# A change to a kernel

A Trainium2 kernel in raw Bass. Each change is traced through the code before it is run; then its result is given, and at the end why.

## The kernel

This version passes the check below. Parts that the changes do not touch are left out, as marked.

~~~python
from contextlib import ExitStack
from concourse.bass import DynSlice
class Steps:
    def __init__(self, eng, sem):
        self.eng, self.sem, self.base, self.count = eng, sem, 0, 0
    def done(self, instruction):
        instruction.then_inc(self.sem, 1)
        self.count += 1
    def settle(self):
        self.eng.wait_ge(self.sem, self.base + self.count)
    def mark(self):
        return self.base + self.count
# ... lines 13 to 18 left out
def gps_layer(nc, x, src, dst, edge_weight, gnn_W, gnn_b, mix_Wq, mix_Wkv, mix_Wproj, mix_bproj,
# ... lines 20 to 26 left out
    P = 128
    N, C = x.shape
    E = src.shape[0]
    KC = C // P
    NB = -(-N // P)
    LAST = N - (NB - 1) * P
    PAIRS = NB // 2
# ... lines 34 to 37 left out
    NG = -(-E // P)
    GC = 21
    K = -(-NG // GC)
    NGP = K * GC
# ... lines 42 to 47 left out
    STEP = 3
    M = K // STEP
# ... lines 50 to 52 left out
    G8 = 8
    PER = R // G8
# ... lines 55 to 57 left out
    assert NB * 2 * (G8 - 1) + CG <= SLOTS and K % STEP == 0 and NCOL >= NGP and M % 5 == 0 and TAIL_REST
    SET, SETS, RING = 4, 4, 8
    TT = -(-((NG * P + NB * (P - 1)) // P) // SET) * SET
    RSEG = -(-TT // P)
    TC = RSEG * P
    LIST = 1 << (TC * P // G8 + SLOTS // G8 - 1).bit_length()
    PART_MAX = 4
    TSETS = TT // SET
    CONTEXT_SETS, MIX_SETS = 3, 5
    CONTEXT_FIRST = RING
# ... lines 68 to 74 stand in the diff
    SP_SPAN, SP_SET = 16, 27
    ACT_SPAN, ACT_SET = 20, 37
    SP_FETCHED = (TSETS - 1 - SP_SET) // SP_SPAN + 1
# ... lines 78 to 81 left out
    assert len(fetched_of) == SP_FETCHED + ACT_FETCHED and max(fetched_of) < TSETS
# ... lines 83 to 85 left out
    TURNS = PAIRS // TURN
# ... lines 87 to 90 left out
    CR = C + 4
    BT = C + KH + 4
    UX = [(4 * n * P + EXPERTS * (2 * P - 1)) // (2 * P) for n in HALF_PAIRS]
# ... lines 94 to 98 left out
    assert (ROUTED + UNIT_RING + 3) % 4 == 0
    assert PAIRS % TURN == 0 and max(UX) <= P and UXS % 4 == 0 and UX[0] % 4 == 1 and KH == 4
    assert KC * HID == KH * C and NB % 4 == 2 and KC == 2 and 4 * C == 1024 and HID == 512
    h_table = nc.dram_tensor("h_table", (NB * P, C), F32, kind="Internal").ap()
    xt_dram = nc.dram_tensor("xt_dram", (PAIRS, P, KC * 2 * P), F32, kind="Internal").ap()
    lists = nc.dram_tensor("lists", (G8 * LIST, G8 * PIECES), BF16, kind="Internal").ap()
    block_dram = nc.dram_tensor("block_dram", (NCOL * P,), BF16, kind="Internal").ap()
    xtile_dram = nc.dram_tensor("xtile_dram", (2, 2, P), I32, kind="Internal").ap()
    x_sorted = [nc.dram_tensor(f"x_sorted{i}", (UX[i] * 2 * P, CR), F32, kind="Internal").ap() for i in range(2)]
    with ExitStack() as whole:
        def sem(name):
            return whole.enter_context(nc.semaphore(name))
        def sb(name, shape, dtype, scope=whole):
            return scope.enter_context(nc.sbuf_tensor(name, shape, dtype))
# ... lines 113 to 116 left out
        rstd = sb("rstd", [P, NB], F32)
        stats = sb("stats", [P, TB, 6], F32)
        turn_stats = sb("turn_stats", [P, TB, 2], F32)
# ... lines 120 to 125 stand in the diff
        block_g = sb("block_g", [P, NCOL, 2], BF16, sorting)
        counts = sb("counts", [P, K, GC, 2], F32, sorting)
        place_f = sb("place_f", [P, K, GC, 2], F32, sorting)
        place_i = sb("place_i", [P, K, GC, 2], I32, sorting)
        place_bf = sb("place_bf", [P, K, GC, 2, 2], BF16, sorting)
        run_n = sb("run_n", [P, 3, K], F32, sorting)
        run_i = sb("run_i", [P, 4, K], I32, sorting)
        run_f = sb("run_f", [P, 9, K], F32, sorting)
        spill_at = sb("spill_at", [P, -(-K // 4), 4], F32, sorting)
        is_block = sb("is_block", [P, 1], F32, sorting)
        first_q = sb("first_q", [P, K, PER, 2], BF16, sorting)
        jump_bf = sb("jump_bf", [P, K, 4], BF16, sorting)
        tiles_i = sb("tiles_i", [P, 1], I32, sorting)
        dest_i = sb("dest_i", [P, K, PER], I32, sorting)
# ... lines 140 to 142 left out
        blank_rows = sb("blank_rows", [P, 2, 2, CR], F32, sorting)
# ... lines 144 to 151 left out
        pos_i = sb("pos_i", [P, 3, GS], I32, sorting)
        pos_f = sb("pos_f", [P, GS], F32, sorting)
# ... lines 154 to 159 stand in the diff
        row_sq = sb("row_sq", [P, NB], F32, sorting)
        row_scale = sb("row_scale", [P, NB], F32, sorting)
# ... lines 162 to 180 left out
        sorting.close()
        acc = sb("acc", [P, NB, CR], F32)
# ... lines 183 to 193 stand in the diff
        records = sb("records", [P, TC, 3], I32, early)
        tile_row = sb("tile_row", [1, TC], I32, early)
        w_cat = sb("w_cat", [P, KC, 3 * C], F32, early)
# ... lines 197 to 203 stand in the diff
        fetched = sb("fetched", [P, 2, 2, C], F32, early)
        fetch_f = sb("fetch_f", [P, FETCHED], F32, early)
        fetch_row = sb("fetch_row", [FETCHED, P], I32, early)
        inputs = ExitStack()
        read_back = sb("read_back", [P, 2, G8, P * PIECES], BF16, inputs)
        joined = sb("joined", [P, 2, P, PIECES], BF16, inputs)
        found = sb("found", [P, TC, 2], I32, inputs)
# ... lines 211 to 213 left out
        mix_w = sb("mix_w", [P, KC, C], F32, early)
        ksum = sb("ksum", [P, KC, P], F32, early)
        ctx_t = sb("ctx_t", [P, KC, P], F32, early)
        ctx = sb("ctx", [P, KC, P], F32, early)
        xt_in = sb("xt_in", [P, 2, KC, 2 * P], F32, early)
        x_in = sb("x_in", [P, 2, 2, C], F32, early)
        exp_kq = sb("exp_kq", [P, 2 * C], F32, early)
        relu_kq = sb("relu_kq", [P, 2 * C], F32, early)
        act_kq = sb("act_kq", [P, 2 * C], F32, early)
        v_sb = sb("v_sb", [P, 2, KC, P + 2], F32, early)
        early.close()
# ... lines 225 to 258 left out
        bank = [whole.enter_context(nc.psum_tensor(f"bank{i}", [P, 512], F32)) for i in range(8)]
# ... lines 260 to 262 left out
        s_dve = sem("s_dve")
        s_act = sem("s_act")
# ... lines 265 to 270 stand in the diff
        s_x_pair = [sem(f"s_x_pair{i}") for i in range(4)]
        s_wload = sem("s_wload")
        s_zeroed = sem("s_zeroed")
        s_blank = sem("s_blank")
# ... lines 275 to 290 left out
        s_looked = sem("s_looked")
        s_found = sem("s_found")
        s_dest = sem("s_dest")
        s_hot_w = sem("s_hot_w")
# ... lines 295 to 297 left out
        s_late = sem("s_late")
        s_read_back = [sem(f"s_read_back{i}") for i in range(2)]
        s_join_psum = sem("s_join_psum")
        s_joined = sem("s_joined")
# ... lines 302 to 305 left out
        s_tile_psum = sem("s_tile_psum")
        s_tile_row = sem("s_tile_row")
        s_wt_psum = sem("s_wt_psum")
        s_wt = sem("s_wt")
# ... lines 310 to 314 left out
        s_proj = sem("s_proj")
# ... lines 316 to 340 left out
        s_acc_made = sem("s_acc_made")
# ... lines 342 to 373 left out
        fx_end, hid_n = 2 * UNIT_RING * CR, 2 * KH * 2 * P
        fx = acc[:, 0:2 * UNIT_RING, :].rearrange("p (s j) c -> p s j c", j=2)
        hid_t = acc_flat[:, fx_end:fx_end + hid_n].rearrange("p (s k n) -> p s k n", s=2, k=KH)
        w1_now = acc_flat[:, fx_end + hid_n + 4 * C:fx_end + hid_n + 4 * C + 2 * KC * HID].rearrange("p (s n) -> p s n", s=2)
        assert fx_end + hid_n + 4 * C + 2 * KC * HID <= 2 * HALF_BEGIN[1] * CR
# ... lines 379 to 381 left out
        LISTED = [64 * len(range(i, K, 4)) for i in range(4)]
        PARTS = [(0, 1), (1, 5), (5, 9), (9, RSEG)]
# ... lines 384 to 410 left out
        BLANK = -(-UX[1] // M)
        N_BLANKS = 2 + 2 * -(-UX[1] // BLANK)
        def blank_units(eng, half, first, end):
            to = x_sorted[half].rearrange("(t j p) c -> j p t c", j=2, p=P)
            for j in range(2):
                eng.dma_start(to[j][:, first:end, :],
                              blank_rows[:, half, j, :].unsqueeze(1).to_broadcast([P, end - first, CR])).then_inc(s_blank, 16)
        STORED = [16 * len(range(i, PAIRS, 4)) for i in range(4)]
# ... lines 419 to 422 left out
        def _(sp):
# ... lines 424 to 432 left out
            sp.dma_start(gnn_w[:, :, :], gnn_W.rearrange("(k p) n -> p k n", p=P)).then_inc(s_first_w, 16)
# ... lines 434 to 441 left out
                load_group(j)
            sp.wait_ge(s_block, 1)
# ... lines 444 to 449 stand in the diff
            sp.wait_ge(s_const, 2)
            for h in range(G8):
                wide = lists[h * LIST:h * LIST + TC * P // G8, :].rearrange("(p t) c -> p (t c)", p=P)
                sp.dma_start(wide.rearrange("p (n c) -> p n c", c=2 * C),
                             zeros_list[:, 0:C].bitcast(BF16).unsqueeze(1).to_broadcast([P, TC * PIECES // (2 * C), 2 * C])).then_inc(s_zeroed, 16)
            blank_units(sp, 0, 0, UX[0])
            def bring_rows(c):
                sp.dma_start(rows[0:NB, c % STEP, :, 0:CG // 3],
                             block_dram[c * CG:(c + 1) * CG].rearrange("(n j) -> n j", n=3).partition_broadcast(NB)).then_inc(s_rows[c % STEP], 16)
            sp.wait_ge(s_hots_read, M)
# ... lines 460 to 462 left out
            for c in range(STEP, K):
                sp.wait_ge(s_hot_t, c - STEP + 1)
                bring_rows(c)
            sp.wait_ge(s_blank, 16 * N_BLANKS)
            for i in range(4):
                sp.wait_ge(s_listed[i], LISTED[i])
            by_list = lists.rearrange("(h r) c -> h r c", h=G8)
            def bring_list(seg):
                sp.dma_start(read_back[:, seg % 2, :, :],
                             by_list[:, seg * P * P // G8:(seg + 1) * P * P // G8, :].rearrange(
                                 "h (t g) c -> t h (g c)", t=P)).then_inc(s_read_back[seg % 2], 16)
# ... lines 474 to 481 stand in the diff
                    sp.dma_start(w_nat[:, 2:6, :], mix_Wkv.rearrange("(a p) c -> p a c", p=P)).then_inc(s_wload, 16)
                    sp.dma_start(w_nat[:, 6:8, :], mix_Wproj.rearrange("(a p) c -> p a c", p=P)).then_inc(s_wload, 16)
# ... lines 484 to 490 left out
            bring_xt(PAIRS - 1, 0)
            bring_xt(0, 1)
            def bring_x(pair):
                if pair >= 2:
                    sp.wait_ge(s_mix, pair - 1)
                if pair == PAIRS - 1:
# ... lines 497 to 503 left out
            for unit in range(PAIRS):
# ... lines 505 to 509 left out
            for g in range(PAIRS):
                if g < 2:
                    sp.wait_ge(s_v_psum, PAIRS)
# ... lines 513 to 519 left out
            def keep(turn):
                first, end = turn * TB, turn * TB + TB
                if turn < TURNS - 1:
                    sp.dma_start(out[first * P:end * P, :].rearrange("(b p) c -> p b c", p=P),
                                 acc[:, first:end, 0:C]).then_inc(s_kept[turn], 16)
                else:
                    sp.dma_start(out[first * P:(NB - 1) * P, :].rearrange("(b p) c -> p b c", p=P),
                                 acc[:, first:NB - 1, 0:C]).then_inc(s_kept[turn], 16)
                    sp.dma_start(out[(NB - 1) * P:N, :], acc[0:LAST, NB - 1, 0:C]).then_inc(s_kept[turn], 16)
            keep(0)
            sp.dma_start(wg[:, :, :], ffn_Wg.rearrange("(k p) n -> p k n", p=P)).then_inc(s_fin, 16)
            sp.dma_start(gate_b[:, 0, :], ffn_bg.partition_broadcast(P)).then_inc(s_fin, 16)
            sp.dma_start(gate_b[:, 1, :], ffn_bias.partition_broadcast(P)).then_inc(s_fin, 16)
# ... lines 533 to 536 left out
            sp.dma_start(table[:, :, 0:C], ffn_b2.partition_broadcast(P)).then_inc(s_table, 16)
# ... lines 538 to 544 left out
            def load_experts(half):
                sp.dma_start(xtile_row[:, :, half * UX[0]:half * UX[0] + UX[half]],
                             xtile_dram[half, :, 0:UX[half]].unsqueeze(0)).then_inc(s_xtile_row[half], 16)
# ... lines 548 to 575 left out
        def _(pool):
# ... lines 577 to 591 left out
            steps.done(pool.iota(spill_at[:, :, :], [[0, -(-K // 4)], [SLOTS // G8, 4]], base=TC * P // G8, channel_multiplier=0,
# ... lines 593 to 601 left out
            pool.affine_select(out=spill_at[:, :, :], in_=spill_at[:, :, :], pattern=[[0, -(-K // 4)], [0, 4]], compare_op=ALU.is_ge,
# ... lines 603 to 613 left out
            steps.settle()
            pool.tensor_copy(ident_s[:, :], ident[:, :])
            pool.affine_select(out=diff_f[:, :], in_=ident[:, :], pattern=[[-1, P]], compare_op=ALU.not_equal,
# ... lines 617 to 622 stand in the diff
                pool.wait_ge(s_dest, c // STEP + 1)
                pass_gate()
                for i in range(PER):
                    pool.indirect_dma_start(
                        out=lists, out_offset=Offset(ap=dest_i[:, c, i:i + 1], axis=0),
                        in_=placed[:, c % 4, i * G8 * PIECES:(i + 1) * G8 * PIECES], in_offset=None).then_inc(s_listed[c % 4], 16)
            for i in range(4):
                pool.wait_ge(s_listed[i], LISTED[i])
            for slot in range(4):
                pool.wait_ge(s_xt_out[slot], STORED[slot])
                pool.wait_ge(s_h_out[slot], STORED[slot])
            pool.iota(iota_tile[:, :], [[1, TC]], base=0, channel_multiplier=0, allow_small_or_imprecise_dtypes=True)
            steps.done(pool.tensor_copy(ident_bf[:, :], ident[:, :]))
            steps.settle()
            pool.engine_nop().then_inc(s_late, 1)
            pool.iota(iota_n[:, :], [[1, P]], base=0, channel_multiplier=0, allow_small_or_imprecise_dtypes=True)
            pool.iota(lane[:, :], [[1, 1]], base=0, channel_multiplier=1, allow_small_or_imprecise_dtypes=True)
# ... lines 640 to 644 left out
            heads = head_mask[:, :].rearrange("p (h d) -> p h d", d=HD)
            steps.done(pool.affine_select(out=heads, in_=heads, pattern=[[-HD, P // HD], [0, HD]],
                                          compare_op=ALU.is_ge, fill=0.0, base=0, channel_multiplier=1))
# ... lines 648 to 657 stand in the diff
                pass_gate()
                for j in range(SET - (k in fetched_of)):
                    pool.indirect_dma_start(
# ... lines 661 to 674 left out
            pool.iota(acc[:, :, C:C + 1], [[P, NB], [0, 1]], base=0, channel_multiplier=1, allow_small_or_imprecise_dtypes=True)
# ... lines 676 to 683 left out
            steps.done(pool.tensor_tensor(acc[:, NB - 1, C:C + 1], acc[:, NB - 1, C:C + 1], past_end[:, :], ALU.subtract))
            steps.settle()
            def send(half, i):
                b, k = 2 * HALF_BEGIN[half] + i // 2, i % 2
                pool.indirect_dma_start(
                    out=x_sorted[half], out_offset=Offset(ap=token_pos[:, b, k:k + 1], axis=0),
                    in_=acc[:, b, :], in_offset=None).then_inc(s_sent[half], 16)
# ... lines 691 to 699 left out
            pool.wait_ge(s_blank, 16 * N_BLANKS)
# ... lines 701 to 712 left out
            for u in range(UX[0]):
                if u == ROUTED:
                    pool.wait_ge(s_route_done, 2)
                    pool.wait_ge(s_fxn, PAIRS)
# ... lines 717 to 721 left out
            assert sent == sends
# ... lines 723 to 729 left out
        def _(act):
            steps = Steps(act, s_act)
            for r in range(-(-SEG // 4)):
                n = min(4, SEG - 4 * r) * P
                act.wait_ge(s_block_psum, r + 1)
                act.activation(block_g[:, 4 * P * r:4 * P * r + n, :],
                               bank[7 - r % 2][:, 0:n].unsqueeze(2).to_broadcast([P, n, 2]), ACT.Copy).then_inc(s_block_g, 1)
# ... lines 737 to 757 left out
            def load_pair(g):
# ... lines 759 to 762 left out
                if g < PAIRS - 1:
# ... lines 764 to 775 left out
            for k in range(-(-M // BANK_BATCHES)):
                first, last = k * BANK_BATCHES, min((k + 1) * BANK_BATCHES, M)
                act.wait_ge(s_hots_read, last)
                act.activation(by_group[0:NB, first * GS:last * GS, :].rearrange("p g h -> p (g h)"),
                               bank[k][0:NB, 0:2 * GS * (last - first)], ACT.Copy).then_inc(s_counts, 1)
            words_bf = record_0[:, :, :].rearrange("p g w -> p (g w)").bitcast(BF16).rearrange("p (g c) -> p g c", c=PIECES)
            for i in range(TURNED):
                act.wait_ge(s_turned, i + 1)
                ps = bank[7 - 2 * (i % 2)]
                if i < SEG:
                    act.activation(words_bf[:, i * P:(i + 1) * P, :], ps[:, :].rearrange("p (c t) -> p t c", c=PIECES),
                                   ACT.Copy).then_inc(s_turned_out, 1)
                else:
                    a = (i - SEG) * 4 * P
                    n = min(4 * P, NCOL - a)
                    act.activation(rank_g[:, a:a + n], ps[:, 0:n], ACT.Copy, scale=0.5).then_inc(s_turned_out, 1)
            act.wait_ge(s_row_scale, 1)
            def normalise(g):
                act.wait_ge(s_x_pair[g % 4], 16 * (g // 4 + 1) if g < PAIRS - 1 else 16 * (g // 4 + 3))
# ... lines 795 to 801 left out
            def copy_xt(g):
                act.wait_ge(s_xt_psum, g + 1)
                if g >= 4:
                    act.wait_ge(s_proj, g - 3)
                    act.wait_ge(s_xt_out[g % 4], 16 * (g // 4))
                act.activation(x_buf[:, 6 + g % 4, :], bank[5 + g % 2][:, :], ACT.Copy).then_inc(s_xt, 1)
            def copy_h(g):
                act.wait_ge(s_proj, g + 1)
                if g >= 4:
                    act.wait_ge(s_h_out[g % 4], 16 * (g // 4))
                act.activation(x_buf[:, 10 + g % 4, :], bank[g % 2][:, :], ACT.Copy).then_inc(s_h_read, 1)
            def copy_placed(c):
# ... lines 814 to 816 left out
                act.activation(placed[:, c % 4, :], bank[2 + c % 2][:, 0:P], ACT.Copy).then_inc(s_placed_out, 1)
            for m in range(M):
# ... lines 819 to 825 left out
                if g + 1 < PAIRS:
# ... lines 827 to 833 left out
                if g + 1 < PAIRS:
                    copy_xt(g + 1)
                copy_placed(STEP * m + 2)
                store_h(g)
# ... lines 838 to 843 stand in the diff
                if seg >= 2:
                    act.wait_ge(s_back_psum, seg - 1)
                act.activation(joined[:, seg % 2, :, :].rearrange("p s c -> p (s c)"), bank[6 + seg % 2][:, :],
                               ACT.Copy).then_inc(s_joined, 1)
# ... lines 848 to 859 stand in the diff
                    join(seg + 1)
# ... lines 861 to 873 stand in the diff
                    act.wait_ge(s_k, unit)
                act.activation(exp_kq[:, :], bank[4][:, :], ACT.Exp)
# ... lines 876 to 880 left out
                if first:
                    act.activation(v_sb[:, 0, :, 0:P], made[:, 0, :, :], ACT.Copy)
                    act.activation(v_sb[:, 1, :, 0:P], made[:, 1, :, :], ACT.Identity, scale=row_ok[:, 1, 0:1]).then_inc(s_v, 1)
                else:
                    act.activation(v_sb[:, :, :, 0:P], made, ACT.Copy).then_inc(s_v, 1)
            act.wait_ge(s_late, 2)
# ... lines 887 to 889 left out
            for unit in range(PAIRS):
# ... lines 891 to 895 left out
            def split_q(g, first=False):
                act.wait_ge(s_q_psum, g + 1)
                if first:
                    act.wait_ge(s_k, PAIRS)
# ... lines 900 to 903 left out
            for g in range(PAIRS):
# ... lines 905 to 911 left out
            def gate_copies(half):
                first, end = HALF_BEGIN[half], HALF_BEGIN[half] + HALF_PAIRS[half]
                def copy_logits(g):
# ... lines 915 to 917 left out
                    act.activation(logit_t[:, g % 4, :], bank[3 + 3 * (g % 2)][0:EXPERTS, 0:2 * P], ACT.Copy).then_inc(s_logit, 1)
                for g in range(first, end):
                    act.wait_ge(s_xt_psum, PAIRS + g + 1)
# ... lines 921 to 938 left out
            act.activation(rank[:, 0:2 * HALF_PAIRS[1], :].rearrange("p b e -> p (b e)"), bank[5][:, 0:2 * HALF_PAIRS[1] * EXPERTS],
                           ACT.Copy).then_inc(s_rank_out, 1)
            def copy_x(u, slot, first=False):
# ... lines 942 to 944 left out
                act.activation(fx_t[:, slot, :, :].rearrange("p k n -> p (k n)"), bank[0][:, :], ACT.Copy).then_inc(s_fxt, 1)
            w1_all = w1[:, :, :, :].rearrange("p e k n -> p (e k n)")
            def copy_w1(u, slot, expert, first=False):
                if not first:
                    act.wait_ge(s_hid_psum, u * 2 - 2)
                act.activation(w1_now[:, slot, :], w1_all[:, ds(expert, KC * HID)], ACT.Copy).then_inc(s_w1_now, 1)
# ... lines 951 to 966 left out
        def _(pe):
# ... lines 968 to 989 left out
            for i in range(TURNED):
# ... lines 991 to 994 left out
                ps = bank[7 - 2 * (i % 2)]
                if i < SEG:
                    for c in range(PIECES):
                        piece = word[:, c // 2, i, :].bitcast(BF16).rearrange("p (j c) -> p j c", c=2)[:, :, c % 2]
# ... lines 999 to 1008 left out
            pe.wait_ge(s_counts, -(-M // BANK_BATCHES))
# ... lines 1010 to 1012 left out
            nc.tensor.matmul(bank[1][:, 0:K], tri_f[:, :], run_f[:, 4, :], start=True, stop=True).then_inc(s_table_psum, 1)
            pe.wait_ge(s_tables, 3)
            nc.tensor.matmul(bank[2][:, 0:K], diff_f[:, :], run_f[:, 7, :], start=True, stop=True).then_inc(s_table_psum, 1)
            def look(m):
                if m:
                    pe.wait_ge(s_found, m)
# ... lines 1019 to 1037 left out
                last.then_inc(s_looked, 1)
            def place(c):
                pe.wait_ge(s_hot_w, c + 1)
# ... lines 1041 to 1057 left out
            def project(g):
# ... lines 1059 to 1066 left out
                last.then_inc(s_proj, 1)
            pe.wait_ge(s_tables, 4)
            pe.wait_ge(s_turned_out, TURNED)
            pe.wait_ge(s_first_w, 16)
            look(0)
            for m in range(M):
                if m + 1 < M:
# ... lines 1074 to 1079 left out
                if g + 1 < PAIRS:
                    transpose_rows(g + 1)
                place(m * STEP + 2)
                if g + 1 < PAIRS:
                    project(g + 1)
            pe.wait_ge(s_xt, PAIRS)
            pe.wait_ge(s_h_read, PAIRS)
            pe.wait_ge(s_late, 1)
            def join(seg):
                pe.wait_ge(s_read_back[seg % 2], 16 * (seg // 2 + 1))
                if seg >= 2:
                    pe.wait_ge(s_joined, seg - 1)
                for h in range(G8):
                    last = nc.tensor.matmul(bank[6 + seg % 2][:, :], ident_bf[:, :], read_back[:, seg % 2, h, :],
                                            start=(h == 0), stop=(h == G8 - 1))
                last.then_inc(s_join_psum, 1)
            pe.wait_ge(s_past, 1)
            for i in range(-(-TC // 512)):
                n = min(512, TC - 512 * i)
                nc.tensor.matmul(bank[i][0:1, 0:n], ones_bf[0:NB, 0:1], past_tile[0:NB, 512 * i:512 * i + n],
                                 start=True, stop=True).then_inc(s_tile_psum, 1)
            def aggregate(k, slot, first=False):
                pe.wait_ge(s_select, k + 1)
                pe.wait_ge(s_message[slot % SETS], 16 * gathered_of(k))
                if k in fetched_of:
                    queue, nth = fetched_of[k]
                    pe.wait_ge(s_fetched[queue][nth % 2], 16 * P * (nth // 2 + 1))
                if not (first and slot < 2):
                    pe.wait_ge(s_added, k - 1)
                for j in range(SET):
                    ps = bank[(slot % 2) * 2 + j // 2][:, (j % 2) * C:(j % 2 + 1) * C]
                    rows_of = fetched[:, queue, nth % 2, :] if k in fetched_of and j == SET - 1 else message[:, slot % SETS, j, :]
# ... lines 1112 to 1131 stand in the diff
                for c in range(PIECES):
# ... lines 1133 to 1147 stand in the diff
                    for k in range(KC):
                        last = nc.tensor.matmul(ps[:, u * C:(u + 1) * C], xt_in[:, half, k, u * P:(u + 1) * P],
                                                w_cat[:, k, cols:cols + C], start=(k == 0), stop=(k == KC - 1))
# ... lines 1151 to 1164 left out
            def aggregate_sets(first_set, count):
                for s in range(count):
                    aggregate(first_set + s, (first_set + s) % RING)
                    yield s
            def context_unit(unit):
                half = unit % 2
                for s in aggregate_sets(CONTEXT_FIRST + unit * CONTEXT_SETS, CONTEXT_SETS):
# ... lines 1172 to 1176 left out
                    elif s == 1:
# ... lines 1178 to 1180 left out
                    elif s == CONTEXT_SETS - 1:
# ... lines 1182 to 1184 left out
            for unit in range(PAIRS):
                context_unit(unit)
            for s in aggregate_sets(WEIGHT_FIRST, SETS):
# ... lines 1188 to 1192 left out
                elif s == 2:
# ... lines 1194 to 1198 left out
            def mix_unit(g):
                first, half = g == 0, g % 2
                for slot in aggregate_sets(MIX_FIRST + g * MIX_SETS, MIX_SETS):
                    if slot == 0:
                        pe.wait_ge(s_xt_in[half], 16 * (len(range(half, PAIRS, 2)) + g // 2 + 1))
# ... lines 1204 to 1213 left out
                    elif slot == 2:
# ... lines 1215 to 1223 left out
                    elif slot == MIX_SETS - 1:
# ... lines 1225 to 1227 left out
                        pe.wait_ge(s_x_in[half], g // 2 * 16 + (48 if g == PAIRS - 1 else 16))
# ... lines 1229 to 1240 left out
            def f_transpose(g):
                pe.wait_ge(s_fxn, g + 1)
                if g >= 2:
                    pe.wait_ge(s_xt, PAIRS + g - 1)
# ... lines 1245 to 1249 left out
            def gate(g):
                pe.wait_ge(s_xt, PAIRS + g + 1)
# ... lines 1252 to 1356 left out
        def _(dve):
# ... lines 1358 to 1369 left out
            V.engine_nop().then_inc(s_block, 1)
# ... lines 1371 to 1438 left out
            dve.wait_ge(s_counts, -(-M // BANK_BATCHES))
# ... lines 1440 to 1516 left out
            V.engine_nop().then_inc(s_tables, 1)
# ... lines 1518 to 1531 left out
            def find_runs(m):
                n = STEP * PER
                first = first_q[:, m * STEP:(m + 1) * STEP, :, :].rearrange("p k i u -> p (k i) u")
                V.tensor_tensor(from_q[:, :, 2:P + 2].rearrange("p i (n u) -> p i n u", u=2), pairs_q.to_broadcast([P, n, P // 2, 2]),
                                first.unsqueeze(2).to_broadcast([P, n, P // 2, 2]), ALU.is_ge).then_inc(s_from_q, 1)
            def found_step(m, ahead):
                dve.wait_ge(s_looked, m + 1)
# ... lines 1539 to 1557 left out
                V.engine_nop().then_inc(s_found, 1)
                if m:
                    dve.wait_ge(s_hot_w, m * STEP)
                for i, pair in ((1, q_pair), (2, r_pair)):
                    steps.done(V.tensor_copy(pair[:, :, :], pos_i[:, i, :].unsqueeze(2).to_broadcast([P, GS, 2])))
                steps.settle()
            WORD_STEPS = (512 - P) // (2 * GS)
            def bring_words(m):
                if m:
                    dve.wait_ge(s_hot_w, m * STEP)
                n = min(WORD_STEPS, M - m) * GS
                steps.done(V.tensor_copy(bank[7][:, 0:2 * n], record_0[:, m * GS:m * GS + n, :].rearrange("p g w -> p (g w)").bitcast(F32)))
            def hot_words(c, hot_r_made, between):
# ... lines 1571 to 1574 left out
                steps.done(V.tensor_tensor(hot_q[:, i, :, :].rearrange("p g (n u) -> p g n u", u=2),
                                           (pairs_psum if i == 1 else pairs_q).to_broadcast([P, GC, P // 2, 2]),
                                           q_pair[:, mine, :].unsqueeze(2).to_broadcast([P, GC, P // 2, 2]), ALU.is_equal))
# ... lines 1578 to 1582 left out
                V.tensor_tensor(hot_w[:, i, :, :, :], hot_r[:, mine, :].unsqueeze(3).to_broadcast([P, GC, R, 2]),
                                words.unsqueeze(2).to_broadcast([P, GC, R, 2]), ALU.mult).then_inc(s_hot_w, 1)
# ... lines 1585 to 1591 left out
            for m in range(M):
                found_step(m, m + 1 < M)
                steps.done(V.tensor_tensor(hot_r[:, :, :].rearrange("p g (n u) -> p g n u", u=2),
                                           pairs_q[:, :, 0:R // 2, :].to_broadcast([P, GS, R // 2, 2]),
                                           r_pair[:, :, :].unsqueeze(2).to_broadcast([P, GS, R // 2, 2]), ALU.is_equal))
# ... lines 1597 to 1599 left out
                def between(i):
                    if m + 1 < M:
                        find_third(m * STEP + STEP + 1 + i // 3, i % 3)
# ... lines 1603 to 1609 stand in the diff
                                       records[:, k * SET + j, 2:3].bitcast(F32), ALU.is_equal, ALU.mult)
            block_registers = [dve.alloc_register(f"block{j}") for j in range(SET)]
            def add_tile(k, j, blocks):
                to = acc_flat[:, ds(blocks[j], C)]
                ps = bank[k % 2 * 2 + j // 2][:, (j % 2) * C:(j % 2 + 1) * C]
                return V.tensor_tensor(to, to, ps, ALU.add)
            def blocks_of(k):
                return load_offsets(dve, block_registers, tile_row, k * SET, SET, (NB - 1) * CR)
# ... lines 1618 to 1622 left out
            def set_turn(k):
                dve.wait_ge(s_records, part_of(min(k + 1, TSETS - 1)))
                blocks = blocks_of(k - 1)
                if k >= 2:
                    dve.wait_ge(s_added, k - 1)
                dve.wait_ge(s_agg, k)
                for j in range(SET):
                    if k + 1 < TSETS:
                        made = select_tile(k + 1, j)
                        if j == SET - 1:
                            made.then_inc(s_select, 1)
                    if j:
                        steps.reach(at)
                    added = add_tile(k - 1, j, blocks)
                    if j < SET - 1:
                        steps.done(added)
                        at = steps.mark()
                added.then_inc(s_added, 1)
            for nth, (a, b) in enumerate(PARTS):
                dve.wait_ge(s_back_out, b)
                if nth:
                    dve.wait_ge(s_records, nth)
                part = slice(a * P, b * P)
# ... lines 1646 to 1663 left out
                if nth == 0:
                    for i in range(-(-TC // 512)):
                        n = min(512, TC - 512 * i)
                        dve.wait_ge(s_tile_psum, i + 1)
                        V.tensor_scalar(tile_row[:, 512 * i:512 * i + n], bank[i][0:1, 0:n], float(NB - 1), float(CR),
                                        ALU.min, ALU.mult).then_inc(s_tile_row, 1)
                    dve.wait_ge(s_tile_row, -(-TC // 512))
# ... lines 1671 to 1688 stand in the diff
            def block_stats(first_block, j):
                steps.done(V.bn_stats(stats[:, j, :], acc[:, first_block + j, 0:C]))
# ... lines 1691 to 1697 left out
            def invert_std(nth, first_block, count, n):
                dve.wait_ge(s_std, nth)
# ... lines 1700 to 1710 left out
            def normalise(g):
                for u in range(2):
# ... lines 1713 to 1720 stand in the diff
            def plain_sets(first, count):
                for s in range(count):
                    set_turn(first + s)
# ... lines 1724 to 1726 left out
            for unit in range(PAIRS):
# ... lines 1728 to 1733 left out
            for slot in plain_sets(WEIGHT_FIRST, SETS):
                if slot == 0:
                    dve.wait_ge(s_ctx, PAIRS)
# ... lines 1737 to 1741 left out
                    V.engine_nop().then_inc(s_mixw, 1)
                elif slot == 2:
                    dve.wait_ge(s_mixw_psum, 1)
                    V.tensor_copy(ctx_t[:, :, :].rearrange("p h c -> p (h c)"), bank[4][:, 0:KC * P]).then_inc(s_mixw, 1)
                elif slot == 3:
                    dve.wait_ge(s_mixw_psum, 2)
                    V.tensor_copy(mix_w[:, :, :].rearrange("p k c -> p (k c)"), bank[5][:, :]).then_inc(s_mixw, 1)
            def add_mix(g, k):
                pair = acc[:, ds(g * 2, 2), 0:C]
# ... lines 1751 to 1754 left out
            for g in range(PAIRS):
                for slot in plain_sets(MIX_FIRST + g * MIX_SETS, MIX_SETS):
# ... lines 1757 to 1761 left out
                    elif slot == 3:
# ... lines 1763 to 1768 left out
            for slot in plain_sets(MIX_END, TSETS - MIX_END):
                if slot == 1:
                    add_mix(PAIRS - 1, MIX_END + 1)
# ... lines 1772 to 1809 left out
            def route_half(half):
# ... lines 1811 to 1853 left out
                V.engine_nop().then_inc(s_route, 1)
# ... lines 1855 to 1930 left out
                V.engine_nop().then_inc(s_route_done, 1)
# ... lines 1932 to 2024 left out
~~~

## The check

Each version is built for the chip and then run in the instruction-level simulator with its race detector on. The run must end, and the outputs must be finite and agree with the reference within bounds. A version can fail by a data race, a semaphore race, a deadlock, NaN or inf, wrong values, a read of memory that it has not written, or a refusal by the build. The simulator fills memory that was never written with NaN and refuses most reads of bytes that still belong to an earlier tile. The race detector takes semaphore waits and drains, with what follows from them, as order. Queue order serves between TensorE's matmuls and transposes, except in the row-tile case below; on another engine it does not order a compute instruction's write after an earlier compute instruction's read, whatever the distance. It also counts as data races, when nothing orders them, two engines on one PSUM bank and 32-partition quadrant, reads included; two matmuls from different row tiles of one tiling mode into one bank and quadrant; and two Pool instructions in which different Q7 cores both read or both write the same 16 partitions, the cores being counted from each operand's start partition. A wait on an engine's compute instruction covers its earlier compute instructions. Most reads of SBUF or PSUM bytes last written under another tensor's name are refused, padding included.

## Change 1, to the kernel above

~~~diff
--- before.py
+++ after.py
@@ -68,7 +68,8 @@
     WEIGHT_FIRST = CONTEXT_FIRST + CONTEXT_SETS * PAIRS
     MIX_FIRST = WEIGHT_FIRST + SETS
     MIX_END = MIX_FIRST + MIX_SETS * PAIRS
-    AHEAD_SETS = 5
+    AHEAD_SETS, AHEAD_SEG = RING, 3
+    EARLY_FILL = 10
     XG = 8
     XGROUPS = -(-NB // XG)
     assert MIX_END < TSETS and TSETS * SET <= TC and 2 * PAIRS == NB and PAIRS % 2 and RING == 2 * SETS
@@ -120,6 +121,7 @@
         turn_mark = sb("turn_mark", [P, 1], F32)
         eps_col = sb("eps_col", [P, 1], F32)
         tiles_f = sb("tiles_f", [P, 4], F32)
+        bias_row = sb("bias_row", [P, C], F32)
         sorting = ExitStack()
         record_0 = sb("record_0", [P, NCOL, 2], I32, sorting)
         rank_g = sb("rank_g", [P, NCOL], BF16, sorting)
@@ -154,6 +156,7 @@
         q_pair = sb("q_pair", [P, GS, 2], BF16, sorting)
         r_pair = sb("r_pair", [P, GS, 2], BF16, sorting)
         gnn_w = sb("gnn_w", [P, KC, C], F32, sorting)
+        bias_in = sb("bias_in", [P, 2, C], F32, sorting)
         x_buf = sb("x_buf", [P, 14, 2 * C], F32, sorting)
         row_sum = sb("row_sum", [P, NB], F32, sorting)
         row_neg = sb("row_neg", [P, NB], F32, sorting)
@@ -183,11 +186,9 @@
         acc_flat = acc[:, :, :].rearrange("p b c -> p (b c)")
         LENT = NB // 7 - 3
         lent = acc_flat[:, 7 * LENT * CR:NB * CR]
-        w_nat = lent[:, 0:8 * C].rearrange("p (a c) -> p a c", c=C)
-        bias_in = lent[:, 8 * C:10 * C].rearrange("p (a c) -> p a c", c=C)
-        iota_tile = lent[:, 10 * C:10 * C + TC]
-        past_tile = lent[:, 10 * C + TC:10 * C + TC + TC // 2].bitcast(BF16)
-        assert 10 * C + TC + TC // 2 <= 21 * CR
+        iota_tile = lent[:, 0:TC]
+        past_tile = lent[:, TC:TC + TC // 2].bitcast(BF16)
+        assert TC + TC // 2 <= 21 * CR
         early = ExitStack()
         iota_n = sb("iota_n", [P, P], F32, early)
         ident_bf = sb("ident_bf", [P, P], BF16, early)
@@ -197,7 +198,7 @@
         wp_t = sb("wp_t", [P, KC, C], F32, early)
         head_mask = sb("head_mask", [P, P], F32, early)
         row_ok = sb("row_ok", [P, 2, P], F32, early)
-        bias_row = sb("bias_row", [P, C], F32, early)
+        w_nat = sb("w_nat", [P, 8, C], F32, early)
         message = sb("message", [P, SETS, SET, C], F32, early)
         lane = sb("lane", [P, 1], F32, early)
         select = sb("select", [P, 2, SET, P], F32, early)
@@ -265,6 +266,8 @@
         s_edges = sem("s_edges")
         s_sources = sem("s_sources")
         s_first_w = sem("s_first_w")
+        s_bias = sem("s_bias")
+        s_bias_row = sem("s_bias_row")
         s_x_group = [sem(f"s_x_group{i}") for i in range(3)]
         s_x_read = sem("s_x_read")
         s_row_scale = sem("s_row_scale")
@@ -444,6 +447,8 @@
             sp.dma_start(block_dram.rearrange("(s p j) -> p s j", p=P, j=P),
                          block_a[:, :, :].rearrange("p (s h) j -> p s (h j)", h=2)).then_inc(s_block_dram, 16)
             sp.wait_ge(s_block_dram, 16)
+            sp.dma_start(bias_in[:, 0, :], gnn_b.partition_broadcast(P)).then_inc(s_bias, 16)
+            sp.dma_start(bias_in[:, 1, :], mix_bproj.partition_broadcast(P)).then_inc(s_bias, 16)
             for j in range(3, XGROUPS):
                 sp.wait_ge(s_x_read, j - 2)
                 load_group(j)
@@ -474,8 +479,6 @@
             for slot in range(4):
                 sp.wait_ge(s_xt_out[slot], STORED[slot])
                 sp.wait_ge(s_h_out[slot], STORED[slot])
-            sp.dma_start(bias_in[:, 0, :], gnn_b.partition_broadcast(P)).then_inc(s_first_w, 16)
-            sp.dma_start(bias_in[:, 1, :], mix_bproj.partition_broadcast(P)).then_inc(s_first_w, 16)
             for seg in range(RSEG):
                 if seg == 2:
                     sp.dma_start(w_nat[:, 0:2, :], mix_Wq.rearrange("(a p) c -> p a c", p=P)).then_inc(s_wload, 16)
@@ -617,6 +620,8 @@
                                fill=-1.0, base=1, channel_multiplier=1).then_inc(s_const, 1)
             def pass_gate():
                 pool.sem_inc(s_passed, 1)
+            pool.wait_ge(s_bias, 32)
+            pool.tensor_tensor(bias_row[:, :], bias_in[:, 0, :], bias_in[:, 1, :], ALU.add).then_inc(s_bias_row, 1)
             pool.wait_ge(s_zeroed, 16 * G8)
             for c in range(K):
                 pool.wait_ge(s_placed_out, c + 1)
@@ -648,10 +653,6 @@
             steps.settle()
             steps.done(pool.affine_select(out=heads, in_=heads, pattern=[[HD, P // HD], [0, HD]],
                                           compare_op=ALU.is_ge, fill=0.0, base=HD - 1, channel_multiplier=-1))
-            steps.settle()
-            pool.engine_nop().then_inc(s_late, 1)
-            pool.wait_ge(s_first_w, 48)
-            steps.done(pool.tensor_tensor(bias_row[:, :], bias_in[:, 0, :], bias_in[:, 1, :], ALU.add))
             steps.settle()
             pool.engine_nop().then_inc(s_late, 1)
             def gather_set(k):
@@ -838,6 +839,21 @@
                 if g + 1 < PAIRS:
                     store_xt(g + 1)
                     copy_h(g + 1)
+            def fill_acc(piece):
+                act.activation(acc[:, 7 * piece:7 * piece + 7, 0:C], bias_row[:, :].unsqueeze(1).to_broadcast([P, 7, C]),
+                               ACT.Copy).then_inc(s_acc_made, 1)
+            act.wait_ge(s_bias_row, 1)
+            act.wait_ge(s_hot_w, K)
+            act.wait_ge(s_looked, M)
+            act.wait_ge(s_found, M)
+            for piece in range(EARLY_FILL):
+                fill_acc(piece)
+            act.wait_ge(s_zeroed, 16 * G8)
+            act.wait_ge(s_blank, 16 * N_BLANKS)
+            act.wait_ge(s_proj, PAIRS)
+            act.wait_ge(s_tile_psum, -(-TC // 512))
+            for piece in range(EARLY_FILL, NB // 7):
+                fill_acc(piece)
             found_bf = found[:, :, :].rearrange("p t w -> p (t w)").bitcast(BF16).rearrange("p (t c) -> p t c", c=PIECES)
             def join(seg):
                 act.wait_ge(s_join_psum, seg + 1)
@@ -848,12 +864,9 @@
             def copy_weights():
                 for i in range(4):
                     act.wait_ge(s_wt_psum, i + 1)
-                    ps = bank[i][:, :].rearrange("p (k a n) -> p k a n", k=KC, a=2)
+                    ps = bank[[4, 5, 7, 4][i]][:, :].rearrange("p (k a n) -> p k a n", k=KC, a=2)
                     into = [w_cat[:, :, 2 * C:3 * C], w_cat[:, :, 0:C], w_cat[:, :, C:2 * C], wp_t[:, :, :]][i]
                     act.activation(into.rearrange("p k (a n) -> p k a n", a=2), ps, ACT.Copy).then_inc(s_wt, 1)
-            def fill_acc(piece):
-                act.activation(acc[:, 7 * piece:7 * piece + 7, 0:C], bias_row[:, :].unsqueeze(1).to_broadcast([P, 7, C]),
-                               ACT.Copy).then_inc(s_acc_made, 1)
             join(0)
             for seg in range(RSEG):
                 if seg + 1 < RSEG:
@@ -861,13 +874,7 @@
                 act.wait_ge(s_back_psum, seg + 1)
                 act.activation(found_bf[:, seg * P:(seg + 1) * P, :],
                                bank[4 + seg % 2][:, :].rearrange("p (c t) -> p t c", c=PIECES), ACT.Copy).then_inc(s_back_out, 1)
-                if seg == 1:
-                    act.wait_ge(s_late, 3)
-                if seg == 6:
-                    copy_weights()
-                for piece in range(2 * seg - 2, 2 * seg):
-                    if 0 <= piece < NB // 7:
-                        fill_acc(piece)
+            copy_weights()
             def split_k(unit, first=False):
                 act.wait_ge(s_k_psum, unit + 1)
                 if not first:
@@ -1112,20 +1119,19 @@
                     last = nc.tensor.matmul(ps, select[:, slot % 2, j, :], rows_of, start=True, stop=True)
                 last.then_inc(s_agg, 1)
             def turn_weights():
-                pe.wait_ge(s_tile_row, -(-TC // 512))
                 pe.wait_ge(s_wload, 16 * 3)
                 for i in range(4):
+                    if i == 3:
+                        pe.wait_ge(s_wt, 1)
                     for k in range(KC):
                         for a in range(2):
-                            last = nc.tensor.transpose(bank[i][:, (k * 2 + a) * P:(k * 2 + a + 1) * P],
+                            last = nc.tensor.transpose(bank[[4, 5, 7, 4][i]][:, (k * 2 + a) * P:(k * 2 + a + 1) * P],
                                                        w_nat[:, 2 * i + a, k * P:(k + 1) * P], ident[:, :])
                     last.then_inc(s_wt_psum, 1)
             join(0)
             for seg in range(RSEG):
                 if seg + 1 < RSEG:
                     join(seg + 1)
-                if seg == 5:
-                    turn_weights()
                 pe.wait_ge(s_joined, seg + 1)
                 if seg >= 2:
                     pe.wait_ge(s_back_out, seg - 1)
@@ -1133,15 +1139,16 @@
                     last = nc.tensor.matmul(bank[4 + seg % 2][:, c * P:(c + 1) * P], joined[:, seg % 2, :, c],
                                             ident_bf[:, :], start=True, stop=True)
                 last.then_inc(s_back_psum, 1)
-                if RSEG - 1 - AHEAD_SETS <= seg < RSEG - 1:
-                    if seg == RSEG - 1 - AHEAD_SETS:
-                        pe.wait_ge(s_wt, 4)
-                    aggregate(seg - (RSEG - 1 - AHEAD_SETS), seg - (RSEG - 1 - AHEAD_SETS), True)
-            for k in range(AHEAD_SETS, RING):
-                aggregate(k, k, True)
+                if AHEAD_SEG <= seg < AHEAD_SEG + AHEAD_SETS:
+                    if seg == AHEAD_SEG:
+                        pe.wait_ge(s_tile_row, -(-TC // 512))
+                    aggregate(seg - AHEAD_SEG, seg - AHEAD_SEG, True)
             pe.wait_ge(s_back_out, RSEG)
             pe.wait_ge(s_fetch_f, 1)
             nc.tensor.transpose(bank[6][0:FETCHED, 0:P], fetch_f[:, :], ident[:, :]).then_inc(s_fetch_psum, 1)
+            pe.wait_ge(s_joined, RSEG)
+            turn_weights()
+            pe.wait_ge(s_wt, 4)
             pe.wait_ge(s_late, 2)
             def project_kv(half, ps, cols, signal):
                 for u in range(2):
@@ -1603,7 +1610,7 @@
                 for c in range(STEP):
                     between(2 * c)
                     hot_words(m * STEP + c, made, between)
-            dve.wait_ge(s_late, 2)
+            dve.wait_ge(s_late, 1)
             V.tensor_scalar(past_tile[:, :], iota_tile[:, :], tiles_f[:, 2:3], None, ALU.is_ge).then_inc(s_past, 1)
             def select_tile(k, j):
                 return V.tensor_scalar(select[:, k % 2, j, :], iota_n[:, :], records[:, k * SET + j, 1:2].bitcast(F32),
@@ -1671,18 +1678,15 @@
                     dve.wait_ge(s_late, 2)
                     select_set(0)
                     select_set(1)
-                elif nth == 1:
                     dve.wait_ge(s_acc_made, NB // 7)
-                    set_turn(1)
-                elif nth == 2:
-                    for k in range(2, AHEAD_SETS):
-                        set_turn(k)
+                for k in (range(1, 3), range(3, 6), range(6, 7), range(0))[nth]:
+                    set_turn(k)
             dve.wait_ge(s_records, len(PARTS))
             steps.done(V.tensor_copy(fetch_f[:, 0:SP_FETCHED], records[:, SP_TILE:SP_TILE + (SP_FETCHED - 1) * SP_SPAN * SET + 1:SP_SPAN * SET, 0]))
             steps.done(V.tensor_copy(fetch_f[:, SP_FETCHED:FETCHED], records[:, ACT_TILE:ACT_TILE + (ACT_FETCHED - 1) * ACT_SPAN * SET + 1:ACT_SPAN * SET, 0]))
             steps.settle()
             V.engine_nop().then_inc(s_fetch_f, 1)
-            for k in range(AHEAD_SETS, RING):
+            for k in range(RING - 1, RING):
                 set_turn(k)
             dve.wait_ge(s_fetch_psum, 1)
             V.tensor_copy(fetch_row[:, :], bank[6][0:FETCHED, 0:P]).then_inc(s_fetch_row, 1)
@@ -1713,8 +1717,6 @@
                     b = g * 2 + u
                     last = V.tensor_scalar(acc[:, b, 0:C], acc[:, b, 0:C], row_mean[:, b, 0:1], rstd[:, b:b + 1], ALU.subtract, ALU.mult)
                 last.then_inc(s_fxn, 1)
-            dve.wait_ge(s_late, 3)
-            dve.wait_ge(s_acc_made, NB // 7)
             steps.done(V.memset(v_sb[:, :, :, P:P + 2], 1.0))
             steps.settle()
             dve.wait_ge(s_tile_row, -(-TC // 512))
~~~

### Trace

1. Hunks in diff order.
- `AHEAD_SETS, AHEAD_SEG = RING, 3` (8 sets, from segment 3) and `EARLY_FILL = 10`.
- `bias_row` moves from `early` to `whole`. `bias_in` [P,2,C] moves from `lent` to `sorting`.
- `lent` now holds only `iota_tile` at 0 and `past_tile` at TC. `w_nat` becomes its own tensor in `early`.
- New `s_bias` and `s_bias_row`. SP loads the biases after `s_block_dram`, and the two `s_first_w` loads go.
- Pool adds the biases before `s_zeroed`. One `s_late` increment goes, so the total is 2.
- ACT fills `acc` before `join(0)`, in 10 pieces and then the rest, under listed waits. `copy_weights` moves behind the loop, banks 4, 5, 7, 4.
- PE: `turn_weights` moves behind the fetch transpose, and `aggregate(0..7)` runs in segments 3 to 10.
- DVE: `s_late` 2 becomes 1 for `past_tile`, `set_turn` is redistributed, and two waits before the `v_sb` memset go.

2. Sizes. C = 256, CR = 260, GC = 21. `64 * len(...)` with 16 per DMA gives PER = 4. NB % 4 == 2, seven-block pieces and EARLY_FILL = 10 suit NB = 98, PAIRS = 49 and 14 pieces. K = 75, M = 25 (M % 5 == 0) and RSEG = 13, TC = 1664 suit the asserts: MIX_END = 8+147+4+245 = 404, TSETS about 415. These values are inferred, since the input lines are not printed.

3. Bias path. Does Pool read `bias_in` too early? Both loads give 16 to `s_bias`, and `pool.wait_ge(s_bias, 32)` needs both in full. All operands start at partition 0 in SBUF, so each core keeps its 16 partitions. ACT reads `bias_row` after `act.wait_ge(s_bias_row, 1)`. SP's loads need only `s_block_dram`. Closed. `s_first_w` now ends at 16, and the printed PE wait is `pe.wait_ge(s_first_w, 16)`.

4. `s_late`. The first increment follows `iota_tile`, `ident_bf` and a settle. DVE's wait for 1 covers `iota_tile`. The second follows the head mask. `select_set(0)` still waits for 2, which covers `iota_n`. No printed wait for 3 remains.

5. Early fill. `acc` begins where `record_0` began, as `sorting.close()` precedes it. Blocks 0 to 69 end at 69*1040+1024 = 72784. Sorting bytes: `record_0` 13312, `rank_g` 3328, `block_g` 6656, `counts`, `place_f`, `place_i` and `place_bf` 12600 each: `place_bf` ends near 73700. The early fill therefore stops inside `place_bf`. DVE's and PE's uses of these end with `s_hot_w` K, `s_found` M and `s_looked` M, and `s_bias_row` covers earlier Pool work. Closed on the printed lines; the fit also supports the sizes of step 2.

6. Late fill, blocks 70 to 97 (72800 to 101920). `s_zeroed` and `s_blank` are waited for. `s_tile_psum` follows `s_past`, which follows `s_late` 1, which follows `s_listed`, `s_xt_out` and `s_h_out`. It also follows the reads of `iota_tile` and `past_tile`. Does this deadlock? PE runs the tile matmuls before `join(0)` and needs no fill for them. Closed.

7. Ahead sets. `aggregate(0)` at segment 3 waits for `s_tile_row`, so banks 0 to 3 are free of tile sums. In part 0 DVE does `set_turn(1)` and `set_turn(2)`, needing `s_agg` 2, which PE gives at segment 4 with no further part. `set_turn(3..5)` needs `s_back_out` 5 and `s_agg` 5 (segment 7). `set_turn(6)` needs `s_back_out` 9 and `s_agg` 6 (segment 8). `aggregate(7)` at segment 10 needs `select` 7 and `s_added` 6, both from `set_turn(6)`. Segments 11 and 12 then run, part 3 opens, and `set_turn(7)` follows. No cycle.

8. Weight turning. Bank 4 was last read for segment 12 and bank 5 for segment 11; `s_back_out` RSEG closes both. Bank 7 was read by join 11; `s_joined` RSEG closes it. The reuse of bank 4 waits for `s_wt` 1. The product waits for `s_wt` 4. Closed. `w_nat` is loaded under its new name after SP's waits on blanks, lists and stores. Its 8 KiB in `early` cannot be summed against the limit, as lines are left out.

9. Shifted `lent`. LENT = 14-3 = 11, so `lent` starts at block 77, byte 80080. `iota_tile` was at 80080+10240 = 90320 to 96976 and `past_tile` up to 100304. Now `iota_tile` is 80080 to 86736 and `past_tile` 86736 to 90064. Which sorting tensors lie there? After `place_bf` (near 73700): `run_n` 900, `run_i` 1200, `run_f` 2700, `spill_at` 304, `first_q` 1200, `jump_bf` 600, `dest_i` 1200, two small ones. `dest_i` ends near 81810. Three tensors are left out, then comes `blank_rows`, 2*2*260*4 = 4160 bytes.

10. Does Pool wait for the reads of `blank_rows` before `pool.iota(iota_tile[:, :], ...)`? Its waits are `s_zeroed`, `s_placed_out`, `s_dest`, `s_listed`, `s_xt_out` and `s_h_out`. The blank DMAs read `blank_rows` and increment only `s_blank`. Pool's only printed `pool.wait_ge(s_blank, 16 * N_BLANKS)` comes much later, before sending. SP's wait for `s_blank` leads to `read_back` and `w_nat`, to nothing Pool awaits here. The Trainium skill's DMA page says that another DMA's completion on the same queue or engine shows nothing about an earlier one. So Pool's write is unordered with SP's blank reads wherever the bytes meet.

11. Do they meet? The version before wrote `iota_tile` and `past_tile` at 90320 to 100304 behind similarly weak waits and passed, so `blank_rows` most likely lies clear of that range: below 90320, or from 100304 on. The second needs over 18 KB in the three tensors left out. Below 90320, with a start near 82 to 86 KB, it overlaps the new `iota_tile` or `past_tile`. The 10 KiB of SP-loaded `w_nat` and `bias_in` that used to lie there followed SP's `s_blank` wait; that protection is gone. The lines that fix the exact offset are left out.

12. `v_sb` memset. The dropped `s_late` 3 has no meaning now, and `s_acc_made` was already awaited in part 0. `s_back_out` 13 and `s_fetch_psum` precede it. Closed.

13. Weighing. The counts, banks and set order hold. The likely fault is Pool's `iota_tile`, moved over bytes that blank DMAs still read with no `s_blank` wait: a write after a DMA read that nothing orders. The placing rests on three unseen sizes, so a pass stays possible. A space refusal from the 8 KiB is less likely. The forecast is a data race.

Verdict before the run: it fails with a data race (chance of passing: 40 in 100).

### Result

The version failed with a data race.

~~~text
RaceCondition: Single-core race (core 0)
WRITE(acc) without proper synchronization with prior op READ(blank_rows) that updates s_blank to 16, but this WRITE only waited on s_blank >= 0. The prior op is SDMA packets on HWDGE queue of SP (qSPDynamicHW) engines 0,1,2,3,4,5,6,7,8,9,10,11,12,13,14,15 (#36 on engine 0).
Prior Instruction I-102 :  SP DMACopy out=[dt.float32@x_sorted0_set:[[260, 128], [66560, 49], [1, 260]]] in=[dt.float32@blank_rows_set:[[1040, 128], [0, 49], [1, 260]]] queue=qSPDynamicHW mode=Copy oob_is_err=True cce_op=AluOpType.bypass single_packet=False ant_dge_precooked=True  update:S[s_blank]+=16
Current Instruction I-24767 :  PL Iota wait:S[s_h_out3]>=192 out=[dt.float32@acc_set+20020:[[25480, 128], [1, 1664]]] pattern=[[1, 1664]] base=0 channel_multiplier=0 
~~~

## Trying a fix

Steps 9 to 11 already found this. The current instruction is Pool's `iota_tile` write at offset 20020 = 77 * 260, the start of `lent`; the prior one is SP's read of `blank_rows`, unawaited at `s_blank >= 0`. The repair supplies the full `s_blank` count before that write; `past_tile` then follows through `s_late`.

~~~diff
--- before.py
+++ after.py
@@ -637,4 +637,5 @@
                 pool.wait_ge(s_xt_out[slot], STORED[slot])
                 pool.wait_ge(s_h_out[slot], STORED[slot])
+            pool.wait_ge(s_blank, 16 * N_BLANKS)
             pool.iota(iota_tile[:, :], [[1, TC]], base=0, channel_multiplier=0, allow_small_or_imprecise_dtypes=True)
             steps.done(pool.tensor_copy(ident_bf[:, :], ident[:, :]))
~~~

The full count covers every DMA that reads `blank_rows`, and `s_late` carries that order to DVE's `past_tile`. SP already awaits the same total before `read_back`, so the count is reachable, and no printed blank store depends on this Pool step, so a deadlock is unlikely. The remaining risk is a second race hidden behind the first, where `w_nat` shifts the later tensors of `early` over other sorting bytes. A pass is more likely than not. Chance of passing: 77 in 100.

The patched version failed with a data race.

~~~text
RaceCondition: Single-core race (core 0)
READ(lane) without proper synchronization with prior op WRITE(lane) which is Pool instruction #338, but this READ is only synchronized with Pool instructions through #336.
Prior Instruction I-24773 :  PL Iota out=[dt.float32@lane_set:[[1, 128], [1, 1]]] pattern=[[1, 1]] base=0 channel_multiplier=1 
Current Instruction I-66388 : DVE TensorScalarPtr wait:S[s_dve]>=533 out=[dt.int32@found_a_set:[[512, 128], [1, 128]]] in=[dt.float32@records_set+2:[[4992, 128], [3, 128]], 0, dt.float32@lane_set:[[1, 128], [1, 1]]] op0=AluOpType.is_equal reverse0=False op1=AluOpType.mult reverse1=False apply_transpose=False is_tensor_scalar_addr=False is_scalar_tensor_tensor=False is_tensor_tensor_scan=False negate_second_output=False  update:S[s_dve]++1
~~~

### A second try, on top of the first

The first fault is gone: the run now passes Pool's `iota_tile` write and shows a second race that the first one hid. Pool's `lane` iota is #338, but DVE's read of `lane` is ordered only through #336. Pool writes `iota_n` and `lane` directly after the `engine_nop` that gives the first `s_late` increment, so #336 is likely that nop. The change lowered DVE's wait before `past_tile` from 2 to 1. The old count also covered `lane` for the part loop; step 4 accounted only for `iota_n`. The read likely stands in left-out lines 1646 to 1663, before part 0's printed wait for 2. This repair supplies count 2 before that read. Directly after `past_tile` covers every later reader and keeps the earlier `s_past`.

~~~diff
--- before.py
+++ after.py
@@ -1614,4 +1614,5 @@
             dve.wait_ge(s_late, 1)
             V.tensor_scalar(past_tile[:, :], iota_tile[:, :], tiles_f[:, 2:3], None, ALU.is_ge).then_inc(s_past, 1)
+            dve.wait_ge(s_late, 2)
             def select_tile(k, j):
                 return V.tensor_scalar(select[:, k % 2, j, :], iota_n[:, :], records[:, k * SET + j, 1:2].bitcast(F32),
~~~

The second `s_late` increment follows Pool's write of `lane`, so count 2 orders that write before every DVE read in the part loop. The kernel before the change waited for 2 even earlier, so Pool can reach it without DVE's later work, and a deadlock is unlikely. What remains is a third fault further on: tensors of `early` shifted by `w_nat`, the later weight turning, or a wait in the left-out lines. A pass is likelier than not. Chance of passing: 73 in 100.

The patched version passed the check.

The run confirms that the two waits together pass; the patched version was not run on a chip. The patch cures both missing orders. It gives up overlap: Pool holds `iota_tile` until the blank copies land, and DVE starts its part loop after the head mask. Pool's later printed `s_blank` wait now adds no order. The place of the `lane` read was a guess at left-out lines.

## Why change 1 failed

A write over bytes that a DMA reads must be ordered after that read. The DMA's full completion count gives that order, whether the writer waits for it itself or follows another engine that did; here nothing led from `s_blank` to Pool's write. Before the change `iota_tile` started at byte 90320 of `acc`, likely clear of the blank source; the change moved its start to byte 80080.

The second rule: a wait for a count that a compute instruction raises covers the compute work of the incrementing engine up to that increment, with what that work had itself waited for, and nothing that the engine issues later. The old DVE wait for 2, ahead of the parts, protected `lane`.

On a chip nothing printed orders the blank-copy pair either, so a late blank copy could send iota values into `x_sorted`. Other waits may make that rare in time. Not run on a chip.

The trace in hindsight. Steps 9 to 11 decided the first fault. The result settles step 11's doubt about overlap, which rested on three left-out sizes. Step 5's fit was also partly inference. False: step 10's list of Pool's waits leaves out `s_bias`; SP issues those loads before the blank copies, so the step's conclusion stands. False as worded: step 10, "shows nothing about an earlier one": within one queue of one engine a later descriptor's completion does show that an earlier one has finished reading, though nothing orders DMAs across the 16 engines. Step 4 closed on `select_set(0)` and `iota_n` and missed `lane`; the run after the first try showed that DVE reads it without that order, and the patched version, with the wait for 2 ahead of the parts loop, passed. For the same reason step 13's "The counts, banks and set order hold" was false for the lowered `s_late` count.

To carry over. When a view over freed memory moves, work out which earlier tensors lay at the new bytes and check that the new writes are ordered after every earlier read and write of those bytes, those of DMAs included. When a wait's count is lowered, check every later reader that the old count covered.
